# A change to a kernel

A Trainium2 kernel in raw Bass. Each change is traced through the code before it is run; then its result is given, and at the end why.

## The inputs

From the reference program:

~~~python
kernel_name = 'mk_macaron_d1_jaxref_r4_6d1dfb'
~~~

The reference program's inputs, by name, type and shape:

~~~text
L0_attn_x: float32 [4, 1024, 256]
L0_attn_proj_w: float32 [2, 256, 1024]
L0_attn_proj_b: float32 [2, 1024]
L0_attn_reto_w: float32 [2, 256, 256]
L0_attn_reto_b: float32 [2, 256]
L0_attn_ln1_g: float32 [2, 256]
L0_attn_ln1_b: float32 [2, 256]
L0_attn_ln2_g: float32 [2, 256]
L0_attn_ln2_b: float32 [2, 256]
L0_attn_ffn1_w: float32 [2, 256, 1024]
L0_attn_ffn1_b: float32 [2, 1024]
L0_attn_ffn2_w: float32 [2, 1024, 256]
L0_attn_ffn2_b: float32 [2, 256]
L0_attn_lnf_g: float32 [256]
L0_attn_lnf_b: float32 [256]
L0_ffn_router_w: float32 [256, 16]
L0_ffn_router_bias: float32 [16]
L0_ffn_expert_gate_w: float32 [15, 256, 128]
L0_ffn_expert_up_w: float32 [15, 256, 128]
L0_ffn_expert_down_w: float32 [15, 128, 256]
L0_ffn_conv_w: float32 [128, 256, 3]
L0_ffn_shared_up_w: float32 [256, 128]
L0_ffn_shared_down_w: float32 [128, 256]
~~~

## The kernel

This version passes the check below. Parts that the changes do not touch are left out, as marked.

~~~python
from collections import namedtuple
from contextlib import ExitStack
import math
import numpy as np
import concourse.bass as bass
from concourse import mybir
F32 = mybir.dt.float32
F32R = mybir.dt.float32r
U32 = mybir.dt.uint32
I32 = mybir.dt.int32
BF16 = mybir.dt.bfloat16
ALU = mybir.AluOpType
# ... lines 13 to 15 left out
B, S, D = 4, 1024, 256
TOK = B * S
TILE = 512
SUB = TILE // P
NT = TOK // TILE
# ... lines 21 to 23 left out
NE = E - 1
# ... lines 25 to 49 left out
NL = 2
H = 16
HD = D // H
F = 4 * D
KF = F // P
# ... lines 55 to 57 left out
GROUPS = (range(3, 8), range(0, 3), range(8, 11), range(11, 15))
# ... lines 59 to 97 left out
def run(program):
    for _ in program:
        pass
Moe = namedtuple("Moe", "sync scalar gpsimd vector tensor sems")
def moe(nc, tag, x_sb, ident, lists_in, eps, x_in, out, router_w, router_b, weights, rows, low_dram, level, home, ins, plan, held):
    begins = x_in is not None
    ends = not begins
    PARTS, START, TILES_OF, NBLKS, PAIR0, NPAIRS, FRONT, LATE, PICKED, BATCHES, ROUTES, groups, COMBINE_FROM = plan
    PMAX = max(PARTS)
    own_rows = [rows[b][0:(NBLKS[b] + PARTS[b]) * P, :] for b in range(HALVES)]
    with ExitStack() as ctx:
        def sb(name, shape, dt=F32):
            return ctx.enter_context(nc.sbuf_tensor(f"{tag}_{name}", shape, dt))
# ... lines 111 to 118 left out
        def over(name, shape, dt=F32):
            with ExitStack() as brief:
                return brief.enter_context(nc.sbuf_tensor(f"{tag}_{name}", shape, dt))
# ... lines 122 to 151 left out
        both = sb("both", [P, HALVES, PMAX, E], BF16)
# ... lines 153 to 169 left out
        if begins:
# ... lines 171 to 173 left out
            with ExitStack() as early:
                def sb_early(name, shape, dt=F32):
                    return early.enter_context(nc.sbuf_tensor(f"{tag}_{name}", shape, dt))
# ... lines 177 to 204 left out
                sg = early.enter_context(nc.sbuf_tensor(f"{tag}_sg", [P, TILE], F32))
                sh = early.enter_context(nc.sbuf_tensor(f"{tag}_sh", [P, 2, TILE], F32))
            sg_late = over("sg_late", [P, TILE])
            bg = sb("bg", [P, 2, 2, P])
            bh = sb("bh", [P, 2, 2, P])
            bh_hi = sb("bh_hi", [P, 2, 2, P], F32R)
            bh_lo = sb("bh_lo", [P, 2, 2, P], F32R)
        t_ps = ctx.enter_context(nc.psum_tensor(f"{tag}_t_ps", [P, 2, TILE], F32))
        gu_ps = ctx.enter_context(nc.psum_tensor(f"{tag}_gu_ps", [P, 2, TILE], F32))
        acc_ps = ctx.enter_context(nc.psum_tensor(f"{tag}_acc_ps", [P, 2, TILE], F32))
        low_ps = ctx.enter_context(nc.psum_tensor(f"{tag}_low_ps", [P, 2, TILE], F32))
        hT_ps = low_ps[:, 0, 0:2 * P].rearrange("p (j n) -> p j n", j=2)
        shared_ps = acc_ps[:, :, :].rearrange("p a n -> p (a n)").rearrange("p (s d) -> p s d", d=D)
        def turned(t, late):
            if late:
# ... lines 220 to 226 stand in the diff
            return xT[:, t, :, :] if begins else xT_first[:, t, :, :]
        def routed(t):
            if begins:
                return xT[:, t if t < FRONT else FRONT + t % 2, :, HALO:]
            if t < FRONT:
                return xT_first[:, t, :, HALO:]
            return xT_third[:, :, :] if t == FRONT else xT_slots[:, t % 2, :, HALO:]
        def normal(c):
            if begins:
                return xn[:, c, :]
            t, s = c // SUB, c % SUB
            if t < FRONT:
                return xn_first[:, c, :]
            return (xn_third, xn_middle, xn_middle, xn_sixth, xn_last)[t - FRONT][:, s + SUB * (t == FRONT + 2), :]
# ... lines 241 to 244 left out
        def pre(b):
            bank = low_ps[:, b, :] if begins or b else gu_ps[:, 0, :]
            return bank[:, 0:(PARTS[b] + 1) * NE].rearrange("p (c e) -> p c e", e=NE)
        def pre_flat(b):
            bank = low_ps[:, b, :] if begins or b else gu_ps[:, 0, :]
            return bank[:, 0:(PARTS[b] + 1) * NE]
        if begins:
            logits_ps = (low_ps[:, 0, :], low_ps[:, 1, :], t_ps[:, 0, :])
            turned_logits = (acc_ps[:, 0, :], acc_ps[:, 1, :], acc_ps[:, 0, :])
        else:
            logits_ps = (gu_ps[:, 0, :], low_ps[:, 1, :])
            turned_logits = (gu_ps[:, 1, :], low_ps[:, 0, :])
# ... lines 257 to 264 left out
        below, iota, rev, token, before = listing(P), listing(P), listing(E), listing(COLS), listing(NE * NE)
# ... lines 266 to 268 left out
        weight_in = [sem(f"weight_in{n}") for n in range(NE if begins else len(GROUPS))]
# ... lines 270 to 282 left out
        xn_done, turn_done, halo_done, xT_done = sem("xn_done"), sem("turn_done"), sem("halo_done"), sem("xT_done")
        logits_done, lgT_done, lg_turned, lg_read = sem("logits_done"), sem("lgT_done"), sem("lg_turned"), sem("lg_read")
        s_gu_done, sg_done, sh_done, s_acc_done, shared_added = (
            sem("s_gu_done"), sem("sg_done"), sem("sh_done"), sem("s_acc_done"), sem("shared_added"))
# ... lines 287 to 309 left out
        PIECES = NE
# ... lines 311 to 313 left out
        def weight_here(n):
            if begins:
                return weight_in[n], 16
            g = next(g for g, group in enumerate(GROUPS) if n in group)
            return weight_in[g], 16 * len(GROUPS[g])
# ... lines 319 to 339 left out
        def sync(sp):
# ... lines 341 to 349 left out
            def load_piece(n):
                a = SHARED_COLS + n * EXPERT_COLS
                g = n if begins else next(g for g, group in enumerate(GROUPS) if n in group)
# ... lines 353 to 382 left out
            if begins:
                sp.wait_ge(zeros_set, 1)
                for n in range(1, PIECES):
# ... lines 386 to 389 left out
            else:
# ... lines 391 to 396 left out
                for n in GROUPS[0]:
# ... lines 398 to 404 left out
                for group in GROUPS[1:3]:
                    for n in group:
                        load_piece(n)
                for n in range(LOW_EARLY[1], PIECES):
                    load_low(n)
                for n in GROUPS[3]:
# ... lines 411 to 413 left out
            LAG, KEEP = 3, NPAIRS - PIECES - 3
            for q in range(NPAIRS + LAG):
# ... lines 416 to 419 left out
                if begins and KEEP <= q < KEEP + PIECES:
                    n = q - KEEP
                    sp.dma_start(low_dram[:, piece(n)], w_lo[:, piece(n)].bitcast(F32)).then_inc(low_kept, 16)
            def store(t):
                sp.wait_ge(x_done, (t + 1) * SUB)
                sp.wait_ge(shared_added, t + 1)
# ... lines 426 to 428 left out
            if begins:
                sp.wait_ge(acc_done, NPAIRS)
                sp.wait_ge(low_kept, 16 * PIECES)
# ... lines 432 to 441 left out
            for c in range(COLS - SUB, COLS):
                if begins:
                    sp.wait_ge(x_done, c + 1)
                else:
                    sp.wait_ge(shared_added, NT + c - (COLS - SUB))
# ... lines 447 to 454 left out
        def scalar(act):
            warmed = [0]
            def warm(func):
                nc.scalar.activation(warm_out[:, warmed[0]:warmed[0] + 1], eps[:, :], func)
                warmed[0] += 1
            def root(g):
                tiles = groups[g]
                a, z = tiles[0] * SUB, (tiles[-1] + 1) * SUB
                act.wait_ge(var_done, tiles[-1] + 1)
                nc.scalar.activation(std[:, a:z], mv[:, a:z, 1], ACT.Sqrt, bias=eps[:, :]).then_inc(std_done, 1)
            def normalise(t):
                act.wait_ge(shift_done, group_of(t) + 1)
                if ends and t == 0:
                    freed(act, "projected")
                    freed(act, "queried")
                if ends and t == 4:
                    act.wait_ge(lg_turned, 1)
                if ends and t == 6:
                    act.wait_ge(logits_done, 1)
                if ends and t == 7:
# ... lines 475 to 480 left out
            def evacuate(t, late=False):
                act.wait_ge(turn_done, t + 1 + LATE * late)
                if late:
                    if t == FRONT:
                        act.wait_ge(t_done, NPAIRS)
                    elif t >= FRONT + 2:
                        act.wait_ge(s_gu_done, t - 1)
                    dst = columns(t)[:, :, HALO:]
                else:
                    if begins and t >= FRONT + 2:
                        act.wait_ge(logits_done, route_of(t - 2) + 1)
                    if ends and t == 3:
                        freed(act, "gated")
                    if ends and t in (4, 5):
                        freed(act, "fed")
                        freed(act, "nearly_finished")
                    if ends and t >= 6:
                        act.wait_ge(logits_done, route_of(t - 2) + 1)
                    dst = routed(t)
                nc.scalar.activation(dst, turned(t, late)[:, :, :], ACT.Copy).then_inc(xT_done, 1)
# ... lines 501 to 506 left out
                elif ends and t == FRONT:
                    act.wait_ge(edge_kept, 1)
                    nc.scalar.activation(dst[:, :, 0:HALO], edge[:, :, :], ACT.Copy).then_inc(halo_done, 1)
                else:
                    act.wait_ge(xT_done, t + LATE * late)
                    nc.scalar.activation(dst[:, :, 0:HALO], columns(t - 1)[:, :, TILE:], ACT.Copy).then_inc(halo_done, 1)
                if ends and t == FRONT - 1:
                    act.wait_ge(xT_done, t + 1)
                    nc.scalar.activation(edge[:, :, :], dst[:, :, TILE:], ACT.Copy).then_inc(edge_kept, 1)
            def take_logits(i):
# ... lines 517 to 519 left out
                if ends:
# ... lines 521 to 523 left out
            def high_weights(n):
                act.wait_ge(*weight_here(n))
                nc.scalar.activation(w_hi[:, piece(n)], w_in[:, piece(n)], ACT.Copy).then_inc(act_hi_done, 1)
            def exponent(b):
                act.wait_ge(shifted_done, b + 1)
                nc.scalar.activation(probs[:, 0:PARTS[b], :], lg[:, 0:PARTS[b], :], ACT.Exp).then_inc(ex_done, 1)
            def shared_gate(t):
                act.wait_ge(s_gu_done, t + 1)
                if ends and t == 0:
                    freed(act, "finished")
                if t >= 1:
                    act.wait_ge(sh_done, t)
                nc.scalar.activation(gate_of(t), (gu_ps, t_ps)[t % 2][:, 0, :], ACT.Silu).then_inc(sg_done, 1)
            def high_x(n):
                act.wait_ge(t_done, n + 1)
                if n >= 2:
                    act.wait_ge(gu_done, n - 1)
                nc.scalar.activation(bx_hi[:, n % 2, :, :], t_ps[:, n % 2, :].rearrange("p (j d) -> p j d", j=2),
                                     ACT.Copy).then_inc(x_hi_done, 1)
            def gate(n):
# ... lines 544 to 546 left out
                src = gu_ps[:, n % 2, :].rearrange("p (j g n) -> p j g n", j=2, g=2)[:, :, 0, :]
                nc.scalar.activation(bg[:, n % 2, :, :], src, ACT.Silu).then_inc(gate_done, 1)
# ... lines 549 to 553 left out
            def take_y(n):
# ... lines 555 to 557 left out
                nc.scalar.activation(yb[:, n % 2, :, :], acc_ps[:, n % 2, :].rearrange("p (j d) -> p j d", j=2),
                                     ACT.Copy).then_inc(y_done, 1)
            if begins:
                for t in range(1, NT, 2):
                    act.dma_start(x_sb[:, t * SUB:(t + 1) * SUB, :], tile_view(x_in, t)).then_inc(x_in_done[t], 16)
                root(0)
                normalise(0)
                root(1)
# ... lines 566 to 569 left out
                root(2)
# ... lines 571 to 575 left out
                root(3)
# ... lines 577 to 585 left out
                for n in range(POOL_HI, POOL_HI + 2):
                    high_weights(n)
                take_logits(2)
                for n in range(POOL_HI + 2, PIECES):
                    high_weights(n)
                exponent(1)
                for t in range(FRONT):
                    shared_gate(t)
            else:
                root(0)
                yield
                normalise(0)
                normalise(1)
                yield
                normalise(2)
                normalise(3)
                yield
                for t in range(4):
                    evacuate(t)
                    yield
                take_logits(0)
                yield
# ... lines 608 to 643 stand in the diff
                if n + 2 < NPAIRS:
                    high_x(n + 2)
                if n >= 1:
                    take_y(n - 1)
                high_h(n)
            evacuate(FRONT, True)
            take_y(NPAIRS - 1)
            evacuate(FRONT + 1, True)
            for t in range(FRONT, NT):
                shared_gate(t)
                if begins:
                    if t < FRONT + 2:
                        root_ahead(nc, act, ahead, signals, eps, t - FRONT)
                    for n in HOME_SPLITS[t - FRONT]:
                        act.wait_ge(home_in[n], 16)
# ... lines 659 to 664 left out
        def gpsimd(pool):
# ... lines 666 to 673 left out
            def high_weights(n):
                pool.wait_ge(*weight_here(n))
                pool.tensor_copy(w_hi[:, piece(n)], w_in[:, piece(n)]).then_inc(pool_hi_done, 1)
# ... lines 677 to 683 left out
            def scatter(b):
# ... lines 685 to 687 left out
                elif b == 0:
# ... lines 689 to 705 left out
            if ends:
                yield
            else:
                for n in range(POOL_LO):
                    if n < POOL_HI:
                        high_weights(n)
# ... lines 712 to 723 left out
        def vector(dve):
# ... lines 725 to 729 left out
            def statistics(t):
                if begins:
                    dve.wait_ge(x_in_done[t], 16)
                else:
                    freed(dve, f"final{t}")
# ... lines 735 to 777 left out
            def soften(b):
                peaks(b)
                shift(b)
# ... lines 781 to 786 left out
            def choose(b, k):
                n = PARTS[b]
                link(dve.reduce_max(tops[:, k, 0:n], probs[:, 0:n, :], AX_X))
                link(dve.tensor_tensor(scratch[:, 0:n, :], probs[:, 0:n, :], wide(tops[:, k, 0:n], n), ALU.is_equal))
                yield
                link(dve.tensor_tensor(scratch[:, 0:n, :], scratch[:, 0:n, :], order(n), ALU.mult))
                link(dve.reduce_max(peak[:, 0:n], scratch[:, 0:n, :], AX_X))
                yield
                link(dve.tensor_tensor(picks[:, k, 0:n, :], order(n), wide(peak[:, 0:n], n), ALU.is_equal))
                if k == 0:
                    link(dve.scalar_tensor_tensor(probs[:, 0:n, :], picks[:, 0, 0:n, :], -2.0, probs[:, 0:n, :], ALU.mult, ALU.add))
            def mark(b):
                n = PARTS[b]
                dve.tensor_tensor(both[:, b, 0:n, :], picks[:, 0, 0:n, :], picks[:, 1, 0:n, :], ALU.add).then_inc(both_done, 1)
# ... lines 801 to 848 left out
            def shared_product(t):
                dve.wait_ge(sg_done, t + 1)
                if t >= 2:
                    dve.wait_ge(s_acc_done, t - 1)
                dve.tensor_tensor(hidden(t), gate_of(t), (gu_ps, t_ps)[t % 2][:, 1, :], ALU.mult).then_inc(sh_done, 1)
            def add_shared(t):
                dve.wait_ge(s_acc_done, t + 1)
                if FRONT <= t < NT - begins:
                    dve.wait_ge(x_done, (t + 1) * SUB)
                if ends and t == NT - 1:
                    for s in range(SUB):
                        c = t * SUB + s
                        dve.scalar_tensor_tensor(x_sb[:, c, :], shared_ps[:, s, :], 0.5, x_sb[:, c, :], ALU.mult, ALU.add).then_inc(shared_added, 1)
                    return
                part = x_sb[:, t * SUB:(t + 1) * SUB, :]
                dve.scalar_tensor_tensor(part, shared_ps, 0.5, part, ALU.mult, ALU.add).then_inc(shared_added, 1)
            def low_x(n):
# ... lines 866 to 868 left out
                dve.tensor_tensor(bx_lo[:, n % 2, :, :], t_ps[:, n % 2, :].rearrange("p (j d) -> p j d", j=2),
                                  bx_hi[:, n % 2, :, :].bitcast(F32), ALU.subtract).then_inc(x_lo_done, 1)
            def product(n):
                dve.wait_ge(gate_done, n + 1)
                up = gu_ps[:, n % 2, :].rearrange("p (j g n) -> p j g n", j=2, g=2)[:, :, 1, :]
# ... lines 874 to 880 left out
                dve.tensor_tensor(bh_lo[:, n % 2, :, :], hT_ps, bh_hi[:, n % 2, :, :].bitcast(F32),
                                  ALU.subtract).then_inc(h_lo_done, 1)
            def combine(c):
                dve.wait_ge(shared_added, NT if begins and c >= COLS - SUB else min(c // SUB + 1, FRONT))
                dve.wait_ge(picked_in[c % PICKED], 32 * (c // PICKED + 1))
                dve.scalar_tensor_tensor(x_sb[:, c, :], picked[:, c % PICKED, 0, :], wk[:, 0, c:c + 1],
                                         x_sb[:, c, :], ALU.mult, ALU.add).then_inc(first_added, 1)
                dve.wait_ge(first_added, c + 1)
                dve.scalar_tensor_tensor(x_sb[:, c, :], picked[:, c % PICKED, 1, :], wk[:, 1, c:c + 1],
                                         x_sb[:, c, :], ALU.mult, ALU.add).then_inc(x_done, 1)
            def tables():
                dve.wait_ge(lists_loaded, 48)
                dve.tensor_copy(tri[:, :], below).then_inc(tables_done, 1)
                for b in range(HALVES):
# ... lines 895 to 903 stand in the diff
                yield
                weigh(1)
                yield
                yield from place_blocks(1)
            if begins:
                statistics(0)
                invert(0)
                statistics(1)
                statistics(2)
                invert(1)
                statistics(3)
                statistics(4)
                invert(2)
                tables()
# ... lines 918 to 921 left out
                soften(0)
                share(0)
                run(choose(0, 0))
                run(choose(0, 1))
                mark(0)
                run(plan(0))
                run(place(0))
                weigh(0)
                run(place_blocks(0))
                soften(1)
                share(1)
                run(choose(1, 0))
                shared_product(0)
                run(choose(1, 1))
                mark(1)
                shared_product(1)
                low_weights(POOL_LO)
                run(plan(1))
                run(place(1))
                add_shared(0)
                shared_product(2)
                for n in range(POOL_LO + 1, PIECES):
                    low_weights(n)
                weigh(1)
                run(place_blocks(1))
                add_shared(1)
                shared_product(3)
                add_shared(2)
                add_shared(3)
            else:
# ... lines 952 to 959 left out
                yield
                shift(0)
                yield
                tables()
                share(0)
                yield from choose(0, 0)
                yield
                yield from choose(0, 1)
                mark(0)
                yield
                run(plan(0))
                run(place(0))
                yield
                statistics(5)
# ... lines 974 to 1003 stand in the diff
                    combined += 1
            def finish(columns):
                for c in columns:
                    if c == combined and not ends:
                        dve.wait_ge(x_done, SUB)
                        measure_ahead(dve, ahead, signals, x_sb, 0)
                    if c == combined + 2 and not ends:
                        invert_ahead(dve, ahead, signals, 0)
                        dve.wait_ge(signals[3], 1)
                        dve.wait_ge(stored_first, 16)
                        dve.memset(carrier[:, :], 0.0)
                        apply_ahead(dve, ahead, x_sb, lambda s: x_sb[:, s, :]).then_inc(ahead_applied, 1)
                    if c == combined + 3 and not ends:
                        dve.wait_ge(ahead_applied, 1)
                        measure_ahead(dve, ahead, signals, x_sb, 1)
                    if c == combined + 5 and not ends:
# ... lines 1020 to 1030 left out
            if ends:
                shared_product(3)
                finish(range(16, 19))
                for t in range(4, NT - 1):
                    shared_product(t)
                    finish(range(4 * t + 3, 4 * t + 4))
                    add_shared(t - 1)
                    finish(range(4 * t + 4, 4 * t + (7 if t < NT - 2 else 6)))
                shared_product(NT - 1)
                add_shared(NT - 2)
                finish(range(COLS - 2, COLS))
                add_shared(NT - 1)
                return
            shared_product(4)
            finish(range(combined, a))
            shared_product(5)
            finish(range(a, a + 4))
            add_shared(4)
            finish(range(a + 4, a + 5))
            shared_product(6)
            finish(range(a + 5, a + 8))
            add_shared(5)
            finish(range(a + 8, a + 9))
            shared_product(7)
            finish(range(a + 9, a + 12))
            add_shared(6)
            add_shared(7)
# ... lines 1058 to 1071 left out
        def tensor(pe):
            def turn(t, late=False):
                pe.wait_ge(xn_done, t + 1)
                if late:
                    if t == FRONT:
                        pe.wait_ge(x_lo_done, NPAIRS)
                    elif t == FRONT + 1:
                        pe.wait_ge(h_lo_done, NPAIRS)
                    else:
                        pe.wait_ge(xT_done, t + LATE)
                elif t >= 2:
                    pe.wait_ge(xT_done, t - 1)
                if ends and not late:
                    if t == 0:
                        freed(pe, "masked")
                    if t == 5:
                        freed(pe, "half_measured")
# ... lines 1089 to 1095 stand in the diff
                last.then_inc(turn_done, 1)
            def route(i):
                tiles, n = ROUTES[i], batch_of(i)
                pe.wait_ge(xT_done, tiles[-1] + 1)
                if ends and i == 1:
                    freed(pe, "measured")
                if i == 0:
                    pe.wait_ge(lists_loaded, 48)
                    pe.wait_ge(rw_padded, 1)
                for k in range(KD):
                    for t in tiles:
                        r = t - BATCHES[n][0]
                        last = pe.matmul(logits_ps[n][r * QUAD:(r + 1) * QUAD, :], rw[:, k, :], routed(t)[:, k, :],
                                         start=k == 0, stop=k == KD - 1)
                last.then_inc(logits_done, 1)
# ... lines 1111 to 1115 left out
                for s in range(SUB):
                    last = pe.transpose(turned_logits[i][:, s * n:(s + 1) * n], logits_copy(i)[0:n, s * P:(s + 1) * P], ident[0:n, 0:n])
                last.then_inc(lg_turned, 1)
            def count(b):
                n = PARTS[b]
                if b == 0:
                    pe.wait_ge(tables_done, 1)
                    pe.wait_ge(ones_done, 1)
                    pe.wait_ge(zeroed, 1)
                pe.wait_ge(both_done, b + 1)
                pe.matmul(pre_flat(b), ones[:, :], blank[:, 0:1].broadcast_to([P, (n + 1) * NE]), start=True, stop=False)
                pe.matmul(pre(b)[:, 0:n, :], tri[:, :], both[:, b, 0:n, 0:NE], start=False, stop=False)
                for c in range(n):
                    last = pe.matmul(pre(b)[:, c + 1:, :], ones[:, :], both[:, b, c:c + 1, 0:NE].broadcast_to([P, n - c, NE]),
                                     start=False, stop=c == n - 1)
# ... lines 1131 to 1137 stand in the diff
                if t == 0:
                    pe.wait_ge(shared_loaded, 16)
                if ends and t == 0:
                    pe.wait_ge(planned, 1)
                if t >= 2:
                    pe.wait_ge(sh_done, t - 1)
                for c in range(TAPS):
                    for k in range(KD):
                        w = slice((c * KD + k) * P, (c * KD + k + 1) * P)
                        pe.matmul(ps[:, 0, :], w_sh[:, w], columns(t)[:, k, c:c + TILE], start=c == 0 and k == 0,
                                  stop=c == TAPS - 1 and k == KD - 1)
            def shared_up(t):
                ps = (gu_ps, t_ps)[t % 2]
                for k in range(KD):
                    last = pe.matmul(ps[:, 1, :], w_sh[:, up_at + k * P:up_at + (k + 1) * P], columns(t)[:, k, HALO:],
                                     start=k == 0, stop=k == KD - 1)
                last.then_inc(s_gu_done, 1)
            def shared_down(t):
                pe.wait_ge(sh_done, t + 1)
                if t == 0:
                    if begins:
                        pe.wait_ge(lg_read, len(BATCHES))
                    else:
                        pe.wait_ge(xT_done, 6)
                elif t == FRONT:
# ... lines 1163 to 1170 stand in the diff
                last.then_inc(s_acc_done, 1)
            def turn_x(n):
# ... lines 1173 to 1180 stand in the diff
                        last = pe.transpose(t_ps[:, n % 2, a:a + P], xb[:, n % XB, j, k * P:(k + 1) * P], ident[:, :])
                last.then_inc(t_done, 1)
            def gateup(n, at_w):
                pe.wait_ge(x_lo_done, n + 1)
                if n >= 2:
                    pe.wait_ge(h_done, n - 1)
                for j in range(2):
                    for k in range(KD):
                        w = bass.ds(at_w[j] + k * pair, pair)
                        last = split3(pe, gu_ps[:, n % 2, j * pair:(j + 1) * pair], bx_hi[:, n % 2, j, k * P:(k + 1) * P],
                                      bx_lo[:, n % 2, j, k * P:(k + 1) * P], w_hi[:, w], w_lo[:, w], k == 0, k == KD - 1)
                last.then_inc(gu_done, 1)
            def turn_h(n):
                pe.wait_ge(h_done, n + 1)
                if n >= 1:
# ... lines 1196 to 1201 left out
            def down(n, at_w):
# ... lines 1203 to 1205 left out
                else:
                    pe.wait_ge(shared_added, FRONT)
                for j in range(2):
                    w = bass.ds(at_w[j] + 2 * pair, D)
                    last = split3(pe, acc_ps[:, n % 2, j * D:(j + 1) * D], bh_hi[:, n % 2, j, :], bh_lo[:, n % 2, j, :],
# ... lines 1211 to 1222 left out
            def shared_in(t):
                shared_gate(t)
                shared_up(t)
            if begins:
# ... lines 1227 to 1239 left out
                count(0)
                turn_logits(1)
                route(2)
                shared_in(0)
                turn_logits(2)
                shared_in(1)
                count(1)
                shared_down(0)
                shared_in(2)
                shared_down(1)
                shared_in(3)
                shared_down(2)
                shared_down(3)
            else:
                turn(0)
                turn(1)
                yield
                turn(2)
                turn(3)
                yield
                route(0)
                yield
                turn_logits(0)
                yield
                count(0)
                yield
# ... lines 1266 to 1305 stand in the diff
            for t in range(FRONT + 1, NT):
                shared_in(t)
                if t + 1 < NT:
                    turn(t + 1, True)
                elif begins:
                    pe.wait_ge(first_xn, 1)
                    pe.wait_ge(xT_done, NT + LATE)
                    for k in range(KD):
                        for s in range(SUB):
                            last = pe.transpose(first_ps[:, k, s * P:(s + 1) * P], home.xn[:, s, k * P:(k + 1) * P], ident[:, :])
                    last.then_inc(first_turned, 1)
                shared_down(t - 1)
            shared_down(NT - 1)
        if begins:
            with nc.Block() as block:
                @block.sync
                def _(sp):
                    run(sync(sp))
                @block.scalar
                def _(act):
                    run(scalar(act))
                @block.gpsimd
                def _(pool):
                    run(gpsimd(pool))
                @block.vector
                def _(dve):
                    run(vector(dve))
                @block.tensor
                def _(pe):
                    run(tensor(pe))
# ... lines 1336 to 1340 left out
HOME = [("wp", [KD, 4 * D], True), ("query_decay", [KD, P], False), ("key_decay", [KD, P], False), ("v_b", [NL, 2, D], False),
        ("wr", [KD, D], True), ("w1", [KD, F], True), ("w2", [KF, D], True), ("past", [P], False), ("state_decay", [KD], False),
        ("own_head", [KD, P], False), ("pair_mask", [PH], False), ("norm1", [NL, 2, KD], False), ("norm2", [NL, 2, KD], False),
        ("proj_b", [NL, 8], False), ("ffn1_b", [NL, KF], False), ("bias", [2, D], False), ("normf", [2, D], False),
# ... lines 1345 to 1348 left out
def retention_home(nc):
    with ExitStack() as ctx:
        def sb(name, shape, dt=F32):
            return ctx.enter_context(nc.sbuf_tensor(f"l_{name}", [P, *shape], dt))
# ... lines 1353 to 1365 left out
def weight_pieces(home, ins, layer):
    def rows(w, at):
        return w[at.start * P:at.stop * P, :].rearrange("(k p) i -> p k i", p=P)
    half = KF // 2
# ... lines 1370 to 1397 left out
def retention(nc, h_sb, ident, eps, ins, x_dram, home, next_moe, held):
    tag = "l"
    with ExitStack() as ctx:
        def sb(name, shape, dt=F32):
            return ctx.enter_context(nc.sbuf_tensor(f"{tag}_{name}", shape, dt))
# ... lines 1403 to 1408 left out
        with ExitStack() as shared:
            shared.enter_context(nc.sbuf_tensor(f"{tag}_ahead", [P, NEAR_OLD_AT // 4], F32))
# ... lines 1411 to 1432 left out
        f_hi = sb("f_hi", [P, KF, TILE], F32R)
        with ExitStack() as shared:
            act_f = shared.enter_context(nc.sbuf_tensor(f"{tag}_act_f", [P, KF, TILE], F32))
        f_lo = sb("f_lo", [P, KF, TILE], F32R)
# ... lines 1437 to 1463 left out
        ffn1_done, act_done, f_hi_done, f_lo_done, ffn2_done = (
            sem("ffn1_done"), sem("act_done"), sem("f_hi_done"), sem("f_lo_done"), sem("ffn2_done"))
# ... lines 1466 to 1503 left out
        final = whole(NL * NT - 1)
        last_old = xn2
        held.update(
            gated=(gated_done, SUB * (final.n + 1)), projected=(proj_done, BLOCKS * (final.n + 1)), queried=(k_done, KD * (final.n + 1)),
            projected_out=(reto_done, final.n + 1), first_fed=(ffn1_done, KF * (final.n + 1)), fed=(last_fed, SUB),
            biased=(fed, final.n + 1), masked=(probs_done, NQ * SUB * (final.n + 1)), half_measured=(last_var, 2), measured=(last_var, SUB), nearly_finished=(final_done, NT - 1), finished=(final_done, NT - 1 + SUB))
        held.update({f"final{t}": (final_done, t + 1 if t < NT - 1 else NT - 1 + SUB) for t in range(NT)})
        def hidden_ps(b, f):
            return banks[:, f % 2, :] if b.n == final.n else w_ps[:, f % 2, :]
        def fed_ps(b, s):
            return (w_ps[:, s, 0:D] if s < 2 else rm_ps[:, s - 2, 0:D]) if b.n == final.n else feed_ps[:, s, :]
        def own_count(kind, a):
            return a.at if kind in ("0", "f") else a.n
        with nc.Block() as block:
            @block.sync
            def _(sp):
# ... lines 1520 to 1533 left out
                sp.wait_ge(ffn1_done, KF * NT)
# ... lines 1535 to 1542 left out
                sp.wait_ge(v_done, 2 * (final.n + 1))
                sp.wait_ge(k_done, KD * (final.n + 1))
# ... lines 1545 to 1547 left out
                sp.wait_ge(bT_done, final.n + 1)
                sp.dma_start(last_old[:, :, :], view[NT - 1]).then_inc(last_old_in, 16)
                run(moe)
            @block.scalar
            def _(act):
                def warm(func):
                    column = 0 if func == ACT.Gelu else 1
                    nc.scalar.activation(warm_out[:, column:column + 1], eps[:, :], func)
# ... lines 1556 to 1559 left out
                def root(kind, t):
                    _, mv, std, _, _, var_done, std_done, _ = norms[kind]
                    act.wait_ge(var_done, own_count(kind, t) + 1)
                    nc.scalar.activation(std[:, :], mv[:, :, 1], ACT.Sqrt, bias=eps[:, :]).then_inc(std_done, 1)
# ... lines 1564 to 1572 left out
                def open_gate(a):
                    for g in range(KD):
                        act.wait_ge(proj_done, BLOCKS * a.n + 2 * KD + g + 1)
                        nc.scalar.activation(gate[:, g, :], w_ps[:, g, :], ACT.Silu, bias=proj_b[:, a.layer, 6 + g:7 + g]).then_inc(gate_done, 1)
                def feed(b, f):
                    act.wait_ge(ffn1_done, KF * b.n + f + 1)
                    nc.scalar.activation(act_f[:, f, :], hidden_ps(b, f), ACT.Gelu, bias=ffn1_b[:, b.layer, f:f + 1]).then_inc(act_done, 1)
                    nc.scalar.activation(f_hi[:, f, :], hidden_ps(b, f), ACT.Gelu, bias=ffn1_b[:, b.layer, f:f + 1]).then_inc(f_hi_done, 1)
                def step(a):
                    b, more = around(a)
                    if a is None:
                        for f in range(KF):
                            feed(b, f)
                        root("f", after(b, -1))
# ... lines 1587 to 1593 left out
                        run(moe)
                        return
                    if b is not None:
                        for f in range(KF):
# ... lines 1598 to 1607 left out
                    if more == 0:
                        next(moe)
                        root("f", after(b, -1))
                        next(moe)
                        root("2", a)
                        high_b(a)
                        next(moe)
                        warm(ACT.Gelu)
                        return
                    if more == 2 and after(a, 2).layer == 0:
                        root("0", after(a, 2))
# ... lines 1619 to 1622 left out
                    if more == 2:
                        root("1", after(a, 2))
                    if finishes(b):
                        root("f", after(b, -1))
                    if more == 1:
                        next(moe)
                    root("2", a)
                    warm(ACT.Silu)
                    open_gate(after(a, 1))
                    high_b(a)
                    warm(ACT.Gelu)
# ... lines 1634 to 1637 left out
                root("0", whole(1))
                open_gate(whole(0))
                root("1", whole(1))
                steps(act, step)
            @block.gpsimd
            def _(pool):
# ... lines 1644 to 1684 left out
                def step(a):
                    b, more = around(a)
                    if a is None:
                        run(moe)
# ... lines 1689 to 1717 left out
            def _(dve):
# ... lines 1719 to 1811 left out
                def low_feed(b, f):
                    dve.wait_ge(f_hi_done, KF * b.n + f + 1)
# ... lines 1814 to 1837 left out
                def measure_last(s):
                    stats, mv = norms["f"][:2]
                    dve.wait_ge(last_fed, s + 1)
                    dve.wait_ge(fed, final.n + 1)
                    link(dve.tensor_tensor(tile_of(final, s), tile_of(final, s), fed_ps(final, s), ALU.add))
                    dve.memset(carrier[:, 3:4], 0.0)
                    link(dve.bn_stats(stats[:, s, :], tile_of(final, s)))
# ... lines 1845 to 1859 left out
                def finish_last(s):
# ... lines 1861 to 1865 left out
                    link(dve.scalar_tensor_tensor(tile_of(final, s), tile_of(final, s), mv[:, s, 0:1], normf[:, 0, :],
                                                  ALU.subtract, ALU.mult))
                    dve.scalar_tensor_tensor(tile_of(final, s), tile_of(final, s), rstd[:, s:s + 1], last_old[:, s, :],
                                             ALU.mult, ALU.add).then_inc(final_done, 1)
                def step(a):
                    b, more = around(a)
                    if a is None:
                        for f in range(KF):
# ... lines 1874 to 1891 left out
                        run(moe)
# ... lines 1893 to 1944 left out
                    if a.n >= final.n - 4:
# ... lines 1946 to 1974 left out
            def _(pe):
# ... lines 1976 to 2061 left out
                            last = pe.matmul(m_ps[quad, D + g * P:D + (g + 1) * P], ks[:, w],
                                             v_wide[:, c, g * NQ:(g + 1) * NQ, 0::PH, :], start=True, stop=True)
                    last.then_inc(st_done, 1)
                def feed_in(a, b, f):
                    if f >= 2:
                        pe.wait_ge(f_hi_done, KF * b.n + f - 1)
                    elif a is not None:
                        pe.wait_ge(v_done, 2 * a.n + f + 1)
                    if f == 0:
                        pe.wait_ge(b_lo_done, b.n + 1)
                        if is_number(b, NT * b.layer):
                            weights_ready(pe, b.layer, FFN1)
                    for k in range(KD):
                        w = slice(f * P, (f + 1) * P)
                        last = split3(pe, hidden_ps(b, f), w1_hi[:, k, w], w1_lo[:, k, w], b_hi[:, k, :], b_lo[:, k, :],
# ... lines 2077 to 2089 stand in the diff
                        if b.n == final.n:
                            last.then_inc(last_fed, 1)
                    if b.n < final.n and s == SUB - 1:
                        last.then_inc(ffn2_done, 1)
                def project_out(a, n):
                    pe.wait_ge(gated_done, SUB * (a.n + 1))
                    pe.wait_ge(state_done, n)
                    pe.wait_ge(g_lo_done, a.n + 1)
                    if is_number(a, NT * a.layer):
                        weights_ready(pe, a.layer, RETO)
                    for s in range(SUB):
                        t = slice(s * P, (s + 1) * P)
                        for k in range(KD):
                            last = split3(pe, token_ps[:, s, :], g_hi[:, k, t], g_lo[:, k, t], wr_hi[:, k, :],
                                          wr_lo[:, k, :], k == 0, k == KD - 1)
                    last.then_inc(reto_done, 1)
                def step(a):
                    b, more = around(a)
                    if a is None:
                        for f in range(KF):
# ... lines 2110 to 2113 left out
                        feed_out(b)
                        run(moe)
# ... lines 2116 to 2125 left out
                        if b is not None and c == SUB - 1:
                            for f in FEEDS[c]:
                                feed_in(a, b, f)
                        if more == 0 and c == SUB - 1:
                            next(moe)
                        retain(a, c, k, n)
                        if k < UPDATES:
                            outer(c, n)
                        if b is not None and c < SUB - 1:
                            for f in FEEDS[c]:
                                feed_in(a, b, f)
                    last_state = UPDATES * a.batch + min(UPDATES, SUB * (a.j + 1))
                    if more == 0:
                        feed_out(b, range(0, 1))
                        project_out(a, last_state)
# ... lines 2141 to 2148 stand in the diff
                        feed_out(b)
                    project_out(a, last_state)
                    project(after(a, 1), b)
                    scores(after(a, 1), 0)
                    turn_b(a)
                    project_values(after(a, 1))
                moe = next_moe.tensor(pe)
                pe.sem_inc(aT_done, 1)
                project(whole(0), None)
                scores(whole(0), 0)
                project_values(whole(0))
                steps(pe, step)
        hand_back(nc, sems + next_moe.sems)
def macaron(nc, ins, out):
    with ExitStack() as ctx:
# ... lines 2164 to 2188 left out
def kernel(**inputs):
    import concourse.bacc as bacc
    from concourse.bass_utils import run_bass_kernel_spmd
# ... lines 2192 to 2239 left out
    before = (e[None, :NE] < e[:NE, None]).reshape(1, -1)
# ... lines 2241 to 2243 left out
~~~

## The check

Each version is built for the chip and then run in the instruction-level simulator with its race detector on. The run must end, and the outputs must be finite and agree with the reference within bounds. A version can fail by a data race, a semaphore race, a deadlock, NaN or inf, wrong values, a read of memory that it has not written, or a refusal by the build. The simulator fills memory that was never written with NaN and refuses most reads of bytes that still belong to an earlier tile.

## Change 1, to the kernel above

~~~diff
--- before.py
+++ after.py
@@ -220,7 +220,7 @@
                 return low_ps if t > FRONT else t_ps
             if begins:
                 return (t_ps, gu_ps)[t % 2]
-            return (t_ps, gu_ps, t_ps, gu_ps, t_ps, acc_ps, gu_ps, acc_ps)[t]
+            return (t_ps, gu_ps, t_ps, gu_ps, t_ps, acc_ps, gu_ps, t_ps)[t]
         def columns(t):
             if t >= FRONT:
                 return xT_late[:, t % 2, :, :]
@@ -608,36 +608,40 @@
                 exponent(0)
                 yield
                 root(1)
-                for n in GROUPS[0]:
-                    high_weights(n)
                 yield
                 normalise(4)
                 yield
+                high_weights(3)
+                yield
                 normalise(5)
-                yield
-                for n in GROUPS[1]:
-                    high_weights(n)
+                high_weights(4)
                 yield
                 evacuate(4)
                 evacuate(5)
+                for n in range(5, 8):
+                    high_weights(n)
+                root(2)
                 warm(ACT.Silu)
                 shared_gate(0)
-                root(2)
-                warm(ACT.Silu)
                 normalise(6)
                 normalise(7)
                 shared_gate(1)
                 evacuate(6)
                 evacuate(7)
+                for n in range(0, 2):
+                    high_weights(n)
                 take_logits(1)
-                for n in GROUPS[2]:
-                    high_weights(n)
+                warm(ACT.Exp)
+                high_weights(2)
                 exponent(1)
                 warm(ACT.Silu)
+                for n in range(8, PIECES - 2):
+                    high_weights(n)
                 shared_gate(2)
-                for n in GROUPS[3]:
+            high_x(0)
+            if ends:
+                for n in range(PIECES - 2, PIECES):
                     high_weights(n)
-            high_x(0)
             high_x(1)
             for n in range(NPAIRS):
                 gate(n)
@@ -895,9 +899,6 @@
                     cols = slice(START[b], START[b] + PARTS[b])
                     dve.tensor_scalar_add(slots[:, cols, NE], token[:, cols], float((NBLKS[b] - START[b]) * P)).then_inc(slots_set, 1)
             def rest():
-                yield from choose(1, 1)
-                mark(1)
-                yield
                 yield from plan(1)
                 yield
                 yield from place(1)
@@ -974,30 +975,33 @@
                 yield
                 invert(1)
                 yield
-                shared_product(0)
                 statistics(6)
                 statistics(7)
                 invert(2)
-                add_shared(0)
                 weigh(0)
+                shared_product(0)
                 run(place_blocks(0))
                 shared_product(1)
+                add_shared(0)
+                soften(1)
                 add_shared(1)
-                soften(1)
                 share(1)
+                run(choose(1, 0))
+                run(choose(1, 1))
+                mark(1)
                 shared_product(2)
-                run(choose(1, 0))
-                add_shared(2)
                 later = rest()
             low_x(0)
             low_x(1)
+            if ends:
+                add_shared(2)
             combined = 0
             for n in range(NPAIRS):
                 product(n)
                 if n + 2 < NPAIRS:
                     low_x(n + 2)
                 low_h(n)
-                if ends and n not in (3, 4):
+                if ends:
                     next(later, None)
                 if n >= COMBINE_FROM and combined < PARTS[0]:
                     combine(combined)
@@ -1089,7 +1093,7 @@
                     if t == 6:
                         pe.wait_ge(sh_done, 1)
                     if t == 7:
-                        pe.wait_ge(shared_added, 1)
+                        pe.wait_ge(sh_done, 2)
                 for k in range(KD):
                     for s in range(SUB):
                         last = pe.transpose(turned(t, late)[:, k, s * P:(s + 1) * P], normal(t * SUB + s)[:, k * P:(k + 1) * P], ident[:, :])
@@ -1131,7 +1135,7 @@
                 last.then_inc(pre_done, 1)
             def shared_gate(t):
                 ps = (gu_ps, t_ps)[t % 2]
-                pe.wait_ge(xT_done, t + 1 + LATE if t >= FRONT else NT if begins else 4 + 2 * t)
+                pe.wait_ge(xT_done, t + 1 + LATE if t >= FRONT else NT if begins else (4, 5, 7)[t])
                 pe.wait_ge(halo_done, t + 1)
                 if begins and t == 1:
                     pe.wait_ge(lgT_done, len(BATCHES))
@@ -1163,8 +1167,6 @@
                     pe.wait_ge(y_done, NPAIRS)
                 else:
                     pe.wait_ge(shared_added, t)
-                if ends and t == 1:
-                    pe.wait_ge(xT_done, NT)
                 for s in range(SUB):
                     last = pe.matmul(shared_ps[:, s, :], hidden(t)[:, s * P:(s + 1) * P], w_sh[:, down_at:down_at + D],
                                      start=True, stop=True)
@@ -1173,8 +1175,10 @@
                 pe.wait_ge(loaded[n % XB], 16 * (n // XB + 1))
                 if n >= 2:
                     pe.wait_ge(x_lo_done, n - 1)
+                elif begins:
+                    pe.wait_ge(sh_done, FRONT)
                 else:
-                    pe.wait_ge(sh_done, FRONT)
+                    pe.wait_ge(xT_done, NT)
                 for j in range(2):
                     for k in range(KD):
                         a = (j * KD + k) * P
@@ -1266,40 +1270,39 @@
                 shared_in(0)
                 turn(4)
                 turn(5)
+                shared_in(1)
                 route(1)
                 route(2)
                 shared_down(0)
-                shared_in(1)
                 turn(6)
                 turn(7)
-                shared_down(1)
                 route(3)
                 route(4)
-                shared_gate(2)
+                shared_down(1)
                 turn_logits(1)
-                shared_up(2)
-                shared_down(2)
+                shared_in(2)
             if begins:
                 for n in (POOL_LO - 1, PIECES - 1):
                     low_ready(pe, n)
-            else:
+            turn_x(0)
+            turn_x(1)
+            if ends:
+                shared_down(2)
                 pe.wait_ge(low_in, 16 * PIECES)
                 pe.wait_ge(act_hi_done, PIECES)
-            turn_x(0)
-            turn_x(1)
             load_at(0)
             for n in range(NPAIRS):
                 load_at(n + 1)
                 gateup(n, at_w[n])
                 if n + 2 < NPAIRS:
                     turn_x(n + 2)
+                if ends and n == 0:
+                    count(1)
                 if n == NPAIRS - 1:
                     turn(FRONT, True)
                 if n >= 1:
                     down(n - 1, at_w[n - 1])
                 turn_h(n)
-                if ends and n == 4:
-                    count(1)
             down(NPAIRS - 1, at_w[NPAIRS - 1])
             turn(FRONT + 1, True)
             shared_in(FRONT)
@@ -2077,13 +2080,15 @@
                                       k == 0, k == KD - 1)
                     last.then_inc(ffn1_done, 1)
                 def feed_out(b, subs=range(SUB)):
-                    pe.wait_ge(f_hi_done, KF * (b.n + 1))
+                    if b.n < final.n:
+                        pe.wait_ge(f_hi_done, KF * (b.n + 1))
                     if is_number(b, NT * b.layer):
                         weights_ready(pe, b.layer, FFN2)
                     for s in subs:
                         t = slice(s * P, (s + 1) * P)
                         for f in range(KF):
                             if s == 0:
+                                pe.wait_ge(f_hi_done, KF * b.n + f + 1)
                                 pe.wait_ge(f_lo_done, KF * b.n + f + 1)
                             last = split3(pe, fed_ps(b, s), f_hi[:, f, t], f_lo[:, f, t], w2_hi[:, f, :], w2_lo[:, f, :],
                                           f == 0, f == KF - 1)
@@ -2141,8 +2146,9 @@
                         next(moe)
                         feed_out(b, range(1, 2))
                         next(moe)
+                        feed_out(b, range(2, SUB - 1))
                         turn_b(a)
-                        feed_out(b, range(2, SUB))
+                        feed_out(b, range(SUB - 1, SUB))
                         return
                     turn_a(after(a, 1))
                     if b is not None:
~~~

### Trace

1. Hunks in order.
 - `turned`: tile 7 of the second MoE goes from `acc_ps` to `t_ps`.
 - ACT stream: the `high_weights` calls are spread out, `root(2)` precedes `shared_gate(0)`, a warm-up becomes `Exp`, and pieces 13 and 14 follow `high_x(0)`.
 - `rest()`: loses `choose(1, 1)` and `mark(1)`.
 - DVE stream: `statistics(6)`, `statistics(7)`, `weigh(0)` move ahead of `shared_product(0)`. `add_shared(0)` follows `shared_product(1)`. `choose`/`mark` of half 1 precede `shared_product(2)`. `add_shared(2)` follows `low_x(1)`. The skip at n = 3, 4 goes.
 - PE `turn(7)`: waits `sh_done` 2 instead of `shared_added` 1.
 - PE `shared_gate`: `xT_done` 4, 5, 7 instead of 4, 6, 8.
 - `shared_down(1)`: loses `xT_done` NT.
 - `turn_x(0..1)`: waits `xT_done` NT when `ends`.
 - PE stream: `shared_in(1)` earlier, `shared_down(2)` after `turn_x(1)`, `count(1)` at n = 0.
 - Retention: per-f `f_hi_done` waits for the final block; `turn_b(a)` one sub-block later.

2. `t_ps` users in the second MoE up to `turn_x` are turn 0, 2, 4, shared tile 1, turn 7, then `turn_x`. `shared_gate(1)` waits `xT_done` 5, so evacuations 0 to 4 are complete and tile 4 has left `t_ps`; tile 5 sits in `acc_ps`, so 6 is not needed. `turn(7)` waits `sh_done` 2. That increment is on `shared_product(1)`, which reads `t_ps[:, 1, :]` and itself waits `sg_done` 2, the read of bank 0. Both banks are free. `turn_x(0)` and `turn_x(1)` wait `xT_done` 8, incremented by the evacuation of tile 7. No bank is met by two engines there.

3. `gu_ps` users from shared tile 0 to `gateup` are shared tile 0, turn 6, shared tile 2, then `gateup`. `turn(6)` waits `sh_done` 1; `shared_gate(2)` waits `xT_done` 7, so tile 6 is out. Does `gateup(0)` still follow the reads of shared tile 2, now that `turn_x` no longer waits `sh_done` 3? PE issues `shared_down(2)` before `gateup(0)`, and it carries `pe.wait_ge(sh_done, t + 1)`, which is 3. That closes it.

4. `acc_ps`: tile 5 is written there, and `shared_down(0)` waits `xT_done` 6. `shared_down(1)` waits `shared_added` 1; with tile 7 gone from the banks, the removed `xT_done` NT guarded nothing left. `shared_down(2)` waits `shared_added` 2. `down(0)` waits `shared_added` FRONT = 3, given by `add_shared(2)`, which waits `s_acc_done` 3. The order is complete.

5. `low_ps` and the earlier `count(1)`. It writes `pre(1)` = bank 1, which held `logits_ps[1]`. `take_logits(1)` copies those before the transposes of `turn_logits(1)`, and DVE reaches `mark(1)` only after `soften(1)`, which consumes the turned logits. `count(1)` waits `both_done` 2, after `mark(1)`, so bank 1 is idle. `turn_h(0)` writes bank 0 and `plan(1)` reads bank 1: different banks, which the Trainium skill's PSUM page states may be accessed at once. The bank 0 logits were read by DVE before `low_x(0)`, and `turn_h(0)` depends on that through `gateup(0)`.

6. Can the new PE, ACT and DVE orders wait in a ring? Walk them.
 - PE `shared_in(0)`, `turn(4)`, `turn(5)` need ACT work through normalise 5. ACT evacuates 4 and 5, then `root(2)` waits `var_done` 8, from DVE statistics that now precede `shared_product(0)`. Nothing in those needs `sg_done`. DVE `invert(2)` needs ACT's `root(2)`, which is not behind a gate.
 - ACT gate 0, normalise 6 and 7, gate 1: `shared_in(1)` is already issued on PE and needs only `xT_done` 5 and two halos.
 - DVE product 0, `place_blocks(0)`, product 1 follow; `turn(6)` and `turn(7)` then have `sh_done` 1 and 2.
 - PE routes 3 and 4, `shared_down(1)`: needs `shared_added` 1, and `add_shared(0)` comes before `soften(1)`. `turn_logits(1)` feeds `soften(1)`; ACT's `exponent(1)` follows `shifted_done` 2; `share(1)` follows that.
 - PE `shared_in(2)`, ACT gate 2, DVE product 2 run last.
 No ring shows. The lines after `if ends and t == 7:` in `normalise` are left out, so a wait there on a now later `shared_added` cannot be excluded.

7. The pair start. PE issues `turn_x(0)`, `turn_x(1)`, `shared_down(2)`, then waits `low_in` and `act_hi_done` 15. ACT issues `high_x(0)`, pieces 13 and 14, `high_x(1)`. DVE issues `low_x(0)`, `low_x(1)`, `add_shared(2)`. `high_x(0)` needs `t_done` 1 only, and `low_x(1)` needs ACT's `high_x(1)`, after weights whose DMA SP issues before the pair loads. `add_shared(2)` needs `shared_down(2)`, which needs only product 2 and `shared_added` 2. The chain ends.

8. Does a buffer laid over `sg`/`sh` get written while `shared_down(2)` still reads `sh`? The later allocations printed are `sg_late`, `bg`, `bh`, `bh_hi`, `bh_lo`; all are written after `gu_done` 1, and `gateup(0)` stands behind `shared_down(2)` on PE, whose matmuls complete in program order by the Trainium skill's TensorE page. `bx_hi` and `bx_lo` are written sooner than before, and their allocation is left out. No printed overlap reaches them.

9. Weight order. `GROUPS` gives 3..7, 0..2, 8..10, 11..14. New order: 3, 4, 5..7, 0..1, 2, 8..12, then 13, 14. The sequence is identical, so every `act_hi_done` count names the same piece, and each copy moves only later. ACT yields after `exponent(0)`: five before, five now, so retention's `next(moe)` still stops at the same number. The warm-ups in this stretch remain three, so `warm_out` columns do not grow.

10. DVE tables. `weigh(0)` and `place_blocks(0)` both run before `choose(1, 0)`. `mark(1)` follows `choose(1, 1)` as in the first MoE's stream, with `link` calls between dependent ops. `next(later)` at n = 0 enters `plan(1)` after `low_h(0)`; PE issues `count(1)` before `turn_h(0)`, so its result does not wait on anything DVE has yet to do. Finishing `rest()` earlier can only help half 1's scatter.

11. Retention. For the final block `feed_out` waits, at s = 0, `f_hi_done` and `f_lo_done` to KF·n + f + 1 for each f; after f = 7 all are in, and s = 1..3 follow on the same queue. The operands `f_hi[:, f, t]` are exactly those waited for. Non-final blocks keep the full wait. For the last `a`, sub-blocks are now 0, 1, 2, `turn_b(a)`, 3: all four are issued once, and `ffn2_done` still increments at s = 3. The body of `turn_b` is left out; it was already issued between sub-blocks of the same call.

12. Weighing: each removed wait has a replacement or, with tile 7 gone from `acc_ps`, guarded nothing left there. The riskiest new access is `turn_x(0)` into `t_ps` after tile 7, closed by `pe.wait_ge(xT_done, NT)`; next is `gateup(0)` over `gu_ps`, closed by `shared_down(2)`'s wait on `sh_done`. The remaining doubt lies in lines left out: the waits of `normalise(7)` and the placement of `bx_hi`. The forecast is a pass.

Verdict before the run: it passes the check (chance of passing: 80 in 100).

### Result

The version passed the check. It also gave the right result on a Trainium2 chip.

## Why change 1 passed

A near version failed with a data race:

~~~text
PsumBankConflict: PSUM bank conflict (core 0): PE WRITE(l_w_ps) and the earlier Activation READ(l_w_ps) both use PSUM bank 4, partitions 0-31, and nothing orders them: the earlier instruction is Activation instruction #301 and engine PE is only synchronized with Activation instructions through #299.
Prior Instruction I-6929 : ACT Activation out=[dt.float32r@l_f_hi_set+3072:[[4096, 128], [1, 512]]] in=[dt.float32@l_w_ps_set:[[1024, 128], [1, 512]], dt.float32@l_ffn1_b_set+6:[[16, 128], [1, 1]], 1, 0] func=ActivationFunctionType.Gelu  update:S[l_f_hi_done]++1
[cut]
~~~

From that version to this one:

~~~diff
--- before.py
+++ after.py
@@ -2081,4 +2081,6 @@
                     last.then_inc(ffn1_done, 1)
                 def feed_out(b, subs=range(SUB)):
+                    if b.n < final.n:
+                        pe.wait_ge(f_hi_done, KF * (b.n + 1))
                     if is_number(b, NT * b.layer):
                         weights_ready(pe, b.layer, FFN2)
~~~

The tightest place is `feed_out`. Change 1 relaxes `f_hi_done` to one wait per f, but keeps the full `pe.wait_ge(f_hi_done, KF * (b.n + 1))` before any write, now under `if b.n < final.n:`.

The code shows the need: for a non-final block `hidden_ps` returns `w_ps[:, f % 2, :]`, which ACT's second Gelu in `feed` reads before raising `f_hi_done`. The near version lacks the up-front wait.

Its message names that read: output offset 3072 is 6 × 512, so f = 6, and bias offset +6 is layer 0, so the block is not final. With two activations per f, #299 is likely the f = 5 read, the one that `feed_in` at f = 7 waits for through `KF * b.n + f - 1`. The message does not name PE's writing instruction. Likely it is `feed_out`'s first write, with `feed_ps` lying in `w_ps`; its definition is not printed.

The final block may start early because its hidden values use `banks` and its `fed_ps` uses `w_ps` and `rm_ps`; the definition of `banks` is not printed, so that these are different banks rests on the pass. The deciding rule is the message's: PE write and ACT read of one bank and quadrant must be ordered. The Trainium skill's PSUM page calls such an overlap a hardware error.

The trace in hindsight. The forecast was right. One clause was false: step 9 says "each copy moves only later", but pieces 11 and 12 followed `shared_gate(2)` on ACT before the change and now precede it, in `range(8, PIECES - 2)`; the pass shows no harm from it. Step 11 decided it with "Non-final blocks keep the full wait", but it checked only the operands `f_hi[:, f, t]`; it did not say that the wait also keeps PE off the PSUM bank that ACT still reads, nor why the final block may skip it. Step 12's riskiest access was `turn_x(0)`, not this one. The pass settles, for the simulator, the open doubts about `normalise(7)` and the placement of `bx_hi`; the chip run gave the right result too. Steps 6, 8 and 11 leaned on left-out lines: the waits of `normalise`, the allocation of `bx_hi` and `bx_lo`, and the body of `turn_b`.

To carry over. When one up-front wait is split into per-operand waits, check whether it also kept the matmul's output bank clear of an earlier reader on another engine, and check this for each case that places its outputs in different banks.
